# A change to a kernel

A Trainium2 kernel in raw Bass. Each change is traced through the code before it is run; then its result is given, and at the end why.

## The inputs

From the reference program:

~~~python
kernel_name = 'mk_flamingo_gated_d1_seqx_r8_c1d5ba'
~~~

The reference program's inputs, by name, type and shape:

~~~text
x: float32 [16, 128, 128]
ctx_768: float32 [16, 77, 96]
g_xattn: float32 [1]
g_ffn: float32 [1]
L0_xattn_Wq: float32 [128, 128]
L0_xattn_bq: float32 [128]
L0_xattn_Wkv: float32 [256, 96]
L0_xattn_bkv: float32 [256]
L0_xattn_Wo: float32 [128, 128]
L0_xattn_bo: float32 [128]
L0_ffn_Wg: float32 [4, 128, 4]
L0_ffn_bg: float32 [4, 4]
L0_ffn_W1: float32 [4, 128, 512]
L0_ffn_b1: float32 [4, 512]
L0_ffn_W2: float32 [4, 512, 128]
L0_ffn_b2: float32 [4, 128]
~~~

## The kernel

This version passes the check below. Parts that the changes do not touch are left out, as marked.

~~~python
from contextlib import ExitStack
import concourse.bass as bass
from concourse import mybir
P = 128
F32 = mybir.dt.float32
F32R = mybir.dt.float32r
BF16 = mybir.dt.bfloat16
ALU = mybir.AluOpType
ACT = mybir.ActivationFunctionType
AX = mybir.AxisListType
EPS = 1e-5
def flamingo_gated_block(
    nc: bass.Bass,
    x: bass.AP,
    ctx_in: bass.AP,
    g_xattn: bass.AP,
    g_ffn: bass.AP,
    WqT: bass.AP,
    WkvT: bass.AP,
    WoT: bass.AP,
    columns_in: bass.AP,
    bo: bass.AP,
# ... lines 23 to 27 left out
):
    L, B, D = x.shape
    C, _, M = ctx_in.shape
    ROUNDS, _, E = Wg.shape
    F = W1.shape[2]
    H = 16
    DH = D // H
    SCALE = float(DH) ** -0.5
    HQ = 32 // DH
    NQ = P // 32
    N = B * L
    CH = 512
    NC = N // CH
    TC = CH // P
    NF = F // P
    STEPS = ROUNDS * NC
    HM = HQ * M
    ROUTES = [(i,) for i in range(NC)] + [(i, i + 1) for i in range(NC, STEPS, 2)]
    TP = 2 * TC
    UNITS = STEPS * E
    GATE_OPS = 11
    WIDE_OPS = 10
    assert L == P and D == P and H == HQ * NQ and N % CH == 0 and F == NF * P and B % TC == 0 and NC == 4
    assert M <= P and C <= P and TC * M <= CH and F == CH and NF == 4 and STEPS == B
    KC = 3
    NZ = 2
    PAIRS = NQ // NZ
    HP = NZ * HM
    BLOCKS = -(-HP // P)
    rows_of = [min(P, HP - P * k) for k in range(BLOCKS)]
    assert BLOCKS == 5 and HM <= P * KC
    pieces = []
    for z in range(NZ):
# ... lines 61 to 69 left out
    with ExitStack() as stack:
        def sb(name, shape, dt=F32):
            return stack.enter_context(nc.sbuf_tensor(name, shape, dt))
        def sem(name):
            return stack.enter_context(nc.semaphore(name))
        ps = stack.enter_context(nc.psum_tensor("ps", [P, 8, CH], F32))
# ... lines 76 to 79 left out
        before = sb("before", [P, E, E])
        after = sb("after", [P, E, E])
# ... lines 82 to 84 left out
        NCOL = E * NF + E + 3
# ... lines 86 to 139 left out
        def early(name, shape, dt=F32):
            return attention.enter_context(nc.sbuf_tensor(name, shape, dt))
# ... lines 142 to 156 left out
        cw_d = nc.dram_tensor("cw_rows", (2, TP * E, P), F32).ap()
# ... lines 158 to 193 left out
        job_mm = sem("job_mm")
        job_act = sem("job_act")
# ... lines 196 to 205 left out
        wo_done = sem("wo_done")
        x1_done = sem("x1_done")
        wg_split = sem("wg_split")
        zero_done = sem("zero_done")
# ... lines 210 to 228 left out
        y_done = sem("y_done")
        y_read = sem("y_read")
        added = sem("added")
        fin_mm = sem("fin_mm")
        fin_done = sem("fin_done")
        SC = 0
        TB = 4
        YB = 4
        FIN = (6, 7, 6, 7)
        def acc(b):
            return ps[:, 6 + b % 2, :]
        jobs = {}
        last_on = {}
        read_no = {}
        reads_of = {"act": 0, "dve": 0}
        def job(key, reader, bank):
            jobs[key] = (len(jobs), reader, bank, last_on.get(bank))
            last_on[bank] = key
        def reads(key, reader):
            reads_of[reader] += 1
            read_no[key] = reads_of[reader]
        job(("K", 0), "act", 3)
        job(("XN", "a"), "act", 4)
        job(("Q", "a"), "act", 5)
        job(("V", 0), "act", 7)
        job(("XN", "b"), "act", 4)
        job(("Q", "b"), "act", 5)
        job(("XN", "c"), "act", 4)
        job(("K", 1), "dve", 6)
        job(("V", 1), "act", 7)
        job(("Q", "c"), "act", 5)
        job("BO", "dve", 6)
        last_early = dict(last_on)
        XT_AT = (10, 13)
        LG_AT = (13, 15)
        ROUTER_SLOT = 15
        K_AT = {8: 3}
        V_AT = {10: 3}
        XN_AT = {2: 1, 5: 2, 8: 3}
        Q_AT = {2: 1, 5: 2, 9: 3}
        BUSY = set(XN_AT) | set(Q_AT) | set(XT_AT) | set(LG_AT)
        W_LAG = 0
        GROUPS = (0, 4, 8, 10)
        WD_AT = (1, 1)
        turn = [0]
        def next_job(key, reader):
            job(key, reader, TB + turn[0] % 2)
            turn[0] += 1
        for b in range(B):
            c, r = b // TC + 1, b % TC
            next_job(("PT", b, 2), "act")
            next_job(("PT", b, 1), "act")
            if b in XN_AT:
                next_job(("XN", XN_AT[b]), "act")
            if b in XT_AT:
                next_job(("XT", XT_AT.index(b)), "act")
            if b in LG_AT:
                next_job(("LG", LG_AT.index(b)), "router")
            next_job(("PT", b, 0), "act")
            if b in Q_AT:
                next_job(("Q", Q_AT[b]), "act")
            if b in K_AT:
                next_job(("K", K_AT[b]), "act")
            if b in V_AT:
                next_job(("V", V_AT[b]), "act")
            if b == 0:
                job(("V", 2), "dve", 7)
                job(("K", 2), "dve", 6)
                last_early.update({6: ("K", 2), 7: ("V", 2)})
        next_job(("CWT", 0), "cwT")
        next_job(("XT", 2), "act")
        next_job(("CWT", 1), "cwT")
        reads(("K", 0), "act")
        reads(("XN", "a"), "act")
        reads(("Q", "a"), "act")
        reads(("XN", "b"), "act")
        reads(("V", 0), "act")
        reads(("Q", "b"), "act")
        reads(("XN", "c"), "act")
        reads(("Q", "c"), "act")
        reads(("V", 1), "act")
        reads(("K", 1), "dve")
        reads("BO", "dve")
        reads(("V", 2), "dve")
        reads(("K", 2), "dve")
        for b in range(B):
            reads(("PT", b, 2), "act")
            reads(("PT", b, 1), "act")
            if b in XT_AT:
                reads(("XT", XT_AT.index(b)), "act")
            if b in XN_AT:
                reads(("XN", XN_AT[b]), "act")
            if b in Q_AT:
                reads(("Q", Q_AT[b]), "act")
            reads(("PT", b, 0), "act")
            if b in V_AT:
                reads(("V", V_AT[b]), "act")
            if b in K_AT:
                reads(("K", K_AT[b]), "act")
        reads(("XT", 2), "act")
        def moved(eng, key):
            reader, n = jobs[key][1], read_no.get(key)
            if reader == "act":
                eng.wait_ge(job_act, n)
            elif reader == "dve":
                eng.wait_ge(job_dve, n)
            elif reader == "router":
                eng.wait_ge(gate_step, GATE_OPS * key[1] + 2)
            else:
                eng.wait_ge(cwT_moved, key[1] + 1)
        def written(eng, key):
            eng.wait_ge(job_mm, jobs[key][0] + 1)
        def bank(key):
            return ps[:, jobs[key][2], :]
        def probs_read(b):
            return max(jobs[("PT", b, g)][0] for g in range(3)) + 1
        LN = [(0, "a"), (0, "b"), (0, "c"), (0, 1), (0, 2), (0, 3), (1, 0), (1, 1), (1, 2), (1, 3)]
        def batches(part):
            if part == "a":
                return range(0, 1)
            if part == "b":
                return range(1, 2)
            if part == "c":
                return range(2, TC)
            return range(TC * part, TC * (part + 1))
        def part_of(b):
            return "a" if b == 0 else "b" if b == 1 else "c" if b < TC else b // TC
        def measured(norm, part):
            return sum(len(batches(p)) for _, p in LN[:LN.index((norm, part)) + 1])
        def columns(part):
            at = batches(part)[0] % TC
            return slice(at * L, (at + len(batches(part))) * L)
        POOL_LN = {0: (0, 1), 4: (0, 2), 6: (0, 3), 10: (1, 0), 11: (1, 1), 15: (1, 2)}
        NORMALISE = {1: 1}
        NORMALISE_P = {4: 2, 7: 3}
        MOMENTS = {3: (0, 2), 5: (0, 3), 8: (1, 0), 10: (1, 1), 15: (1, 2)}
        SPLIT_X = {10: 0, 13: 1}
        def chunks(q):
            return len(ROUTES[q])
        def LG(q):
            return bank(("LG", q))[:, 0:TC * 2 * E]
        def gate_ops(q):
            return GATE_OPS * min(q, 2) + WIDE_OPS * max(0, q - 2)
        def CWT(q):
            return (bank(("CWT", q)) if q < 2 else ps[:, 7, :])[0:chunks(q) * TC * E, 0:P]
        SP_PIECES = 6
        WP = E * F // 8
        W_AT = (5, 6, 7, 8, 9, 10, 12, 13)
        WIDE_AT = {1: 2, 5: 3}
        LOGITS_AT = {2: 2, 6: 3}
        ROUTER_AT = {2: 2, 6: 3}
        GATE_AT = {2: 2, 6: 3}
        WEIGHTS_AT = {3: 2, 7: 3}
        CWT_AT = {5: 2, 8: 3}
        MOVE_AT = {5: 2, 8: 3}
# ... lines 384 to 394 left out
        def _(sp):
# ... lines 396 to 413 left out
            def place_v(c):
                moved(sp, ("V", c))
                if c == 0:
                    sp.wait_ge(fill_done, 1)
                if c == 1:
                    sp.wait_ge(refill_done, 1)
                if c >= 2:
                    sp.wait_ge(pv_done, TC * (c - 1))
                for z, j, k, row, row_end, m, m_end in pieces[0:SP_PIECES] if c == 0 else pieces:
                    sp.dma_start(v_st[row:row_end, c % 2, k, z, DH * j:DH * (j + 1), :],
                                 v_sb[m:m_end, c, z, DH * j:DH * (j + 1), :]).then_inc(v_ld[c], 16)
# ... lines 425 to 460 left out
        def _(pool):
# ... lines 462 to 475 left out
            def row_heads_from():
                nc.gpsimd.memset(row_head[:, :, :, :, :], 1.0).then_inc(row_step, 1)
                pool.wait_ge(row_step, 1)
                for z in range(NZ):
                    nc.gpsimd.affine_select(out=row_head[:, z, :, :, :], in_=row_head[:, z, :, :, :],
                                            compare_op=ALU.is_ge, fill=0.0, base=(2 * P - HM) * z,
                                            pattern=[[P, KC], [-M, HQ], [0, DH]],
                                            channel_multiplier=1).then_inc(row_step, 1)
            def row_heads_to():
                pool.wait_ge(row_step, 1 + NZ)
                for z in range(NZ):
                    nc.gpsimd.affine_select(out=row_head[:, z, :, :, :], in_=row_head[:, z, :, :, :],
                                            compare_op=ALU.is_ge, fill=0.0, base=M - 1 - (2 * P - HM) * z,
                                            pattern=[[-P, KC], [M, HQ], [0, DH]],
                                            channel_multiplier=-1).then_inc(row_ready, 1)
            def expert_order():
                nc.gpsimd.memset(wg_w[:, :, :], 0.0).then_inc(zero_done, 1)
                nc.gpsimd.memset(before[:, :, :], 1.0).then_inc(order_step, 1)
                nc.gpsimd.memset(after[:, :, :], 1.0).then_inc(order_step, 1)
                pool.wait_ge(order_step, 2)
                nc.gpsimd.affine_select(out=before[:, :, :], in_=before[:, :, :], compare_op=ALU.is_ge, fill=0.0,
                                        base=-1, pattern=[[1, E], [-1, E]], channel_multiplier=0).then_inc(order_ready, 1)
                nc.gpsimd.affine_select(out=after[:, :, :], in_=after[:, :, :], compare_op=ALU.is_ge, fill=0.0,
                                        base=-1, pattern=[[-1, E], [1, E]], channel_multiplier=0).then_inc(order_ready, 1)
            def rstd_of(norm, c):
                n, tt = LN.index((norm, c)) + 1, slice(batches(c)[0], batches(c)[-1] + 1)
                pool.wait_ge(mv_ready, measured(norm, c))
                nc.gpsimd.tensor_scalar(veps[:, tt], mv[:, tt, 1], EPS, None, ALU.add).then_inc(veps_ready, 1)
                pool.wait_ge(veps_ready, n)
                nc.gpsimd.tensor_tensor(rstd[:, tt], veps[:, tt], minus_half[:, tt], ALU.pow).then_inc(rstd_ready, 1)
            def normalise(c):
                pool.wait_ge(rstd_ready, LN.index((1, c)) + 1)
                written(pool, ("XN", "c" if c == 0 else c))
                for b in range(TC * c, TC * (c + 1)):
                    nc.gpsimd.tensor_scalar(xn[:, b, :], x_sb[:, b, :], mv[:, b, 0:1], rstd[:, b:b + 1],
                                            ALU.subtract, ALU.mult).then_inc(x1n_ready, 1)
            headm = head_mask[:, :].unsqueeze(2).to_broadcast([P, HQ, M])
            def normalise_x(c):
                pool.wait_ge(rstd_ready, LN.index((0, c)) + 1)
                pool.wait_ge(xn_ready, TC * c)
                for b in batches(c):
                    nc.gpsimd.tensor_scalar(xn[:, b, :], x_sb[:, b, :], mv[:, b, 0:1], rstd[:, b:b + 1],
                                            ALU.subtract, ALU.mult).then_inc(xn_ready, 1)
            def stage_k(b):
                s, at = b % 2, slice(b * M, b * M + M)
                moved(pool, ("K", b // TC))
                if b == 1:
                    pool.wait_ge(k_stage, 1)
                if b >= 2:
                    pool.wait_ge(scores_done, b - 1)
                nc.gpsimd.tensor_tensor(k_st[:, s, :].rearrange("p (h m) -> p h m", m=M),
                                        kT[:, at].unsqueeze(1).to_broadcast([P, HQ, M]), headm,
                                        ALU.mult).then_inc(k_stage, 1)
            def add_bias(c):
                if c == 0:
                    moved(pool, "BO")
                pool.wait_ge(xn_ready, TC * (c + 1))
                nc.gpsimd.tensor_tensor(x_sb[:, TC * c:TC * (c + 1), :], x_sb[:, TC * c:TC * (c + 1), :],
                                        bo_row[:, :].unsqueeze(1).to_broadcast([P, TC, D]), ALU.add).then_inc(xadd_done, 1)
            def split_w(p):
                s = slice(p * WP, (p + 1) * WP)
                if p == 0:
                    pool.wait_ge(w_hi, 32)
                    pool.wait_ge(moe_ld, 16 * 2)
                nc.gpsimd.tensor_tensor(w1_lo[:, s], w1_in[:, s], w1_hi[:, s].bitcast(F32),
                                        ALU.subtract).then_inc(w_split, 1)
                nc.gpsimd.tensor_tensor(w2_lo[:, s], w2_in[:, s], w2_hi[:, s].bitcast(F32),
                                        ALU.subtract).then_inc(w_split, 1)
# ... lines 544 to 549 left out
            row_heads_to()
            moved(pool, ("V", 0))
            pool.wait_ge(fill_done, 1)
            for z, j, k, row, row_end, m, m_end in pieces[SP_PIECES:]:
                pool.dma_start(v_st[row:row_end, 0, k, z, DH * j:DH * (j + 1), :],
                               v_sb[m:m_end, 0, z, DH * j:DH * (j + 1), :]).then_inc(v_side, 16)
            for b in range(B):
                if b + 2 < B:
                    stage_k(b + 2)
                if b == 0:
                    pool.wait_ge(small_ld, 16)
                    pool.wait_ge(tg_ready, 1)
                    nc.gpsimd.tensor_scalar(bo_in[:, :], bo_in[:, :], tgates[:, 0:1], None, ALU.mult).then_inc(bo_gated, 1)
                if b == 1:
                    nc.gpsimd.memset(v_st[:, 1, :, :, :, :], 0.0).then_inc(refill_done, 1)
# ... lines 565 to 588 left out
        def _(act):
# ... lines 590 to 595 left out
            def move_v(c):
                written(act, ("V", c))
                nc.scalar.activation(v_sb[:, c, :, :, :],
                                     bank(("V", c))[0:M, :].rearrange("m (b z w) -> m z w b", z=NZ, w=HQ * DH),
                                     ACT.Copy).then_inc(job_act, 1)
            def move_k(c):
                written(act, ("K", c))
                if c == 0:
                    act.wait_ge(cols_ld, 16)
                nc.scalar.activation(kT[:, TC * M * c:TC * M * (c + 1)], bank(("K", c))[:, 0:TC * M],
                                     ACT.Identity, bias=bk_c[:, 0:1]).then_inc(job_act, 1)
            def move_xn(c):
                g, at = batches(c)[0] // TC % 2, columns(c)
                written(act, ("XN", c))
                if c == 2:
                    written(act, ("Q", "c"))
                if c == 3:
                    written(act, ("Q", 1))
                nc.scalar.activation(xnT[:, g, at], bank(("XN", c))[:, at], ACT.Copy).then_inc(job_act, 1)
            def stage_q(c):
                g, at = batches(c)[0] // TC % 2, columns(c)
                written(act, ("Q", c))
                if c == 2 or c == 3:
                    act.wait_ge(scores_done, TC * (c - 1))
                nc.scalar.activation(q_st[:, g, at], bank(("Q", c))[:, at], ACT.Identity,
                                     bias=bq_s[:, 0:1], scale=-SCALE).then_inc(job_act, 1)
            def subtract_most(b):
                if b >= 2:
                    act.wait_ge(job_mm, probs_read(b - 2))
                act.wait_ge(least_done[1], b + 1)
                for h in range(2 * HQ, H):
                    q, j = h // HQ, h % HQ
                    t = nc.scalar.activation(below[:, b % 2, h * M:(h + 1) * M], ps[:, SC + q, j * M:(j + 1) * M],
                                             ACT.Identity, scale=-1.0, bias=least[:, b % 2, h:h + 1])
                t.then_inc(below_done[1], 1)
            def exponentials(b, g):
                written(act, ("PT", b, g))
                if b >= 2:
                    act.wait_ge(pv_done, b - 1)
                lo, hi = GROUPS[g], GROUPS[g + 1]
                nc.scalar.activation(probT[:, b % 2, lo:hi, :],
                                     bank(("PT", b, g))[:, 0:(hi - lo) * L].rearrange("p (c l) -> p c l", l=L),
                                     ACT.Exp).then_inc(job_act, 1)
            def move_cur(c):
                if c < NC - 1:
                    written(act, ("XT", c))
                    nc.scalar.activation(cur[:, CH * c:CH * (c + 1)], bank(("XT", c)), ACT.Copy).then_inc(job_act, 1)
                else:
                    act.wait_ge(xt_done, 1)
                    nc.scalar.activation(cur[:, CH * c:CH * (c + 1)], ps[:, 7, :], ACT.Copy).then_inc(cur_ready, 1)
            def gate(q):
                act.wait_ge(gate_step, gate_ops(q + 1))
                n = chunks(q) * TC
                nc.scalar.activation(th[:, 0:n, :], half_d[:, 0:n, :], ACT.Tanh).then_inc(th_done, 1)
            def move_logits(q):
                act.wait_ge(lgw_done, q - 1)
                if q > 2:
                    act.wait_ge(logits_done, q - 2)
                n = chunks(q)
                nc.scalar.activation(lgs[:, 0:n, :], ps[:, 6, 0:n * P].rearrange("p (s l) -> p s l", s=n),
                                     ACT.Copy).then_inc(lgw_moved, 1)
            def move_cwT(q):
                n = chunks(q) * TC * E
                if q < 2:
                    written(act, ("CWT", q))
                else:
                    act.wait_ge(cwT_done, q - 1)
                if q >= 1:
                    act.wait_ge(cw_st, 16 * q)
                nc.scalar.activation(cwT[0:n, :], CWT(q), ACT.Copy).then_inc(cwT_moved, 1)
# ... lines 666 to 682 left out
            for b in range(B):
                c, r = b // TC + 1, b % TC
                exponentials(b, 2)
                if b not in BUSY and b + 1 < B:
                    subtract_most(b + 1)
                exponentials(b, 1)
                if b in XT_AT:
                    move_cur(XT_AT.index(b))
                if b in XN_AT:
                    move_xn(XN_AT[b])
                if b in BUSY and b + 1 < B:
                    subtract_most(b + 1)
                if b in Q_AT:
# ... lines 696 to 703 left out
            def gelu(u, k):
                act.wait_ge(w1_done, NF * u + k + 1)
                if u >= 1:
                    act.wait_ge(lo_done, NF * (u - 1) + k + 1)
                e = u % E
                nc.scalar.activation(g_sb[:, k, :], ps[:, k, :], ACT.Gelu_apprx_tanh,
                                     bias=b1_c[:, e * NF + k:e * NF + k + 1]).then_inc(gelu_done, 1)
            def high(u, k):
                act.wait_ge(gelu_done, NF * u + k + 1)
                if u >= 2:
                    act.wait_ge(y_done, u - 1)
                nc.scalar.activation(h_hi[:, u % 2, k, :], g_sb[:, k, :], ACT.Copy).then_inc(hi_done, 1)
            def hidden(u):
                gelu(u, 0)
                gelu(u, 1)
                high(u, 0)
                gelu(u, 2)
                high(u, 1)
                gelu(u, 3)
                high(u, 2)
                high(u, 3)
# ... lines 725 to 748 left out
        def _(dve):
            def moments(norm, c):
                if norm == 0:
                    dve.wait_ge(x_first if c == "a" else x_second if c == "b" else x_in[batches(c)[0] // TC], 16)
                else:
                    dve.wait_ge(x1_done, TC * (c + 1))
                for b in batches(c):
                    nc.vector.bn_stats(stats[:, b, :], x_sb[:, b, :]).then_inc(bn_step, 1)
                dve.wait_ge(bn_step, measured(norm, c))
                for b in batches(c):
                    nc.vector.bn_aggr(mv[:, b, :], stats[:, b, :]).then_inc(mv_ready, 1)
            def normalise(c):
                dve.wait_ge(rstd_ready, LN.index((0, c)) + 1)
                for b in batches(c):
                    nc.vector.tensor_scalar(xn[:, b, :], x_sb[:, b, :], mv[:, b, 0:1], rstd[:, b:b + 1],
                                            ALU.subtract, ALU.mult).then_inc(xn_ready, 1)
            def stage_k0():
                moved(dve, ("K", 0))
                dve.wait_ge(headmask_ready, 1)
                headm = head_mask[:, :].unsqueeze(2).to_broadcast([P, HQ, M])
                nc.vector.tensor_tensor(k_st[:, 0, :].rearrange("p (h m) -> p h m", m=M),
                                        kT[:, 0:M].unsqueeze(1).to_broadcast([P, HQ, M]), headm,
                                        ALU.mult).then_inc(k_stage, 1)
            def copy_k(c):
                written(dve, ("K", c))
                nc.vector.tensor_scalar(kT[:, TC * M * c:TC * M * (c + 1)], bank(("K", c))[:, 0:TC * M],
                                        bk_c[:, 0:1], None, ALU.add).then_inc(job_dve, 1)
            def copy_v(c):
                written(dve, ("V", c))
                nc.vector.tensor_copy(v_sb[:, c, :, :, :],
                                      bank(("V", c))[0:M, :].rearrange("m (b z w) -> m z w b", z=NZ, w=HQ * DH)).then_inc(job_dve, 1)
            def smallest(b, half):
                two = slice(2 * half, 2 * half + 2)
                scores = ps[:, SC + 2 * half:SC + 2 * half + 2, 0:HM].rearrange("p q (h m) -> p q h m", m=M)
                dve.wait_ge(scores_done, b + 1)
                if b >= 2 and half == 1:
                    dve.wait_ge(below_done[1], b - 1)
                nc.vector.tensor_reduce(least[:, b % 2, :].rearrange("p (q h) -> p q h", q=NQ)[:, two, :], scores, AX.X,
                                        ALU.min).then_inc(least_done[half], 1)
            def subtract(b):
                scores = ps[:, SC:SC + 2, 0:HM].rearrange("p q (h m) -> p q h m", m=M)
                dve.wait_ge(least_done[0], b + 1)
                if b >= 2:
                    dve.wait_ge(job_mm, probs_read(b - 2))
                nc.vector.tensor_tensor(below[:, b % 2, 0:2 * HM].rearrange("p (q h m) -> p q h m", q=2, m=M),
                                        least[:, b % 2, 0:2 * HQ].rearrange("p (q h) -> p q h", q=2).unsqueeze(3)
                                        .to_broadcast([P, 2, HQ, M]), scores, ALU.subtract).then_inc(below_done[0], 1)
            def invert_sums(b):
                dve.wait_ge(pv_done, b + 1)
                if b >= 1:
                    dve.wait_ge(oT_ready, b)
                nc.vector.reciprocal(rT_sb[:, :], acc(b)[:, L:2 * L]).then_inc(rec_done, 1)
            def normalise_o(b):
                dve.wait_ge(rec_done, b + 1)
                if b >= 2:
                    dve.wait_ge(wo_done, b - 1)
                nc.vector.tensor_tensor(oT_sb[:, b % 2, :], acc(b)[:, 0:L], rT_sb[:, :], ALU.mult).then_inc(oT_ready, 1)
            def add_residual(b):
                dve.wait_ge(wo_done, b + 1)
                dve.wait_ge(xadd_done, b // TC + 1)
                nc.vector.scalar_tensor_tensor(out=x1_sb[:, b, :], in0=acc(b)[:, 2 * L:2 * L + D],
                                               scalar=tgates[:, 0:1], in1=x_sb[:, b, :],
                                               op0=ALU.mult, op1=ALU.add).then_inc(x1_done, 1)
            def split_x(i):
                c = i % NC
                if i < NC - 1:
                    moved(dve, ("XT", c))
                elif i == NC - 1:
                    dve.wait_ge(cur_ready, 1)
                else:
                    dve.wait_ge(added, E * (i - NC) + E)
                    dve.wait_ge(w1_done, E * NF * (i - NC + 1))
# ... lines 821 to 825 left out
            def low(u, k):
                dve.wait_ge(hi_done, NF * u + k + 1)
                if u >= 2:
                    dve.wait_ge(y_done, u - 1)
                nc.vector.tensor_tensor(h_lo[:, u % 2, k, :], g_sb[:, k, :],
                                        h_hi[:, u % 2, k, :].bitcast(F32), ALU.subtract).then_inc(lo_done, 1)
            def share(u):
                e, i = u % E, u // E
                dve.wait_ge(y_done, u + 1)
                dve.wait_ge(cwb_ld[i % NC], 16 * (i // NC + 1))
                if u >= 2:
                    dve.wait_ge(added, u - 1)
                nc.vector.scalar_tensor_tensor(out=contrib[:, u % 2, :], in0=ps[:, YB + u % 2, :],
                                               scalar=b2_c[:, e:e + 1], in1=cwb[i % NC][:, e, :],
                                               op0=ALU.add, op1=ALU.mult).then_inc(y_read, 1)
            def add_share(u):
                c = u // E % NC
                cc = cur[:, c * CH:(c + 1) * CH]
                dve.wait_ge(y_read, u + 1)
                if u >= 1:
                    dve.wait_ge(added, u)
                nc.vector.tensor_tensor(cc, cc, contrib[:, u % 2, :], ALU.add).then_inc(added, 1)
            def router(q, parts=("logits", "ranks")):
                t = [gate_ops(q) + (0 if "logits" in parts else 2)]
                def step(ins):
                    t[0] = t[0] + 1
                    ins.then_inc(gate_step, 1)
                def settle():
                    dve.wait_ge(gate_step, t[0])
                r = ROUTES[q][0] // NC
                T = chunks(q) * TC
                ts = slice(0, T)
                bgr = bg_row[:, r * E:(r + 1) * E].unsqueeze(1).to_broadcast([P, T, E])
                if "logits" in parts:
                    if q < 2:
                        written(dve, ("LG", q))
                        dve.wait_ge(router_ld, 16 * 2)
                    else:
                        dve.wait_ge(logits_done, q - 1)
                    if q < 2:
# ... lines 866 to 868 left out
                        step(nc.vector.tensor_tensor(lg[:, ts, :], lg_v[:, :, E:2 * E], lga[:, ts, :], ALU.add))
                    else:
                        lg_v = ps[:, 6 if q < NC else 7, 0:T * 32].rearrange("p (t w) -> p t w", t=T)
                        step(nc.vector.tensor_tensor(lg[:, ts, :], lg_v[:, :, 0:E], bgr, ALU.add))
                if "ranks" not in parts:
                    return
                if q == 0:
                    dve.wait_ge(order_ready, 2)
# ... lines 877 to 899 left out
            def of_chunk(q, tile, i):
                if q < NC:
                    return tile[:, 0:TC, :]
                return tile[:, :, :].rearrange("p (t n) e -> p n t e", n=2)[:, i]
            def weights(q):
                dve.wait_ge(th_done, q + 1)
# ... lines 906 to 918 left out
            HALF = CH // 2
            HT = TC // 2
            def share_half(h):
                u, e, c = UNITS - 1, E - 1, NC - 1
                at = slice(h * HALF, (h + 1) * HALF)
                dve.wait_ge(y_done, u + 1 + h)
                dve.wait_ge(cwb_ld[c], 16 * ROUNDS)
                dve.wait_ge(added, u - 1)
                nc.vector.scalar_tensor_tensor(out=contrib[:, u % 2, at], in0=ps[:, YB + 1 - h, at],
                                               scalar=b2_c[:, e:e + 1], in1=cwb[c][:, e, at],
                                               op0=ALU.add, op1=ALU.mult).then_inc(y_read, 1)
            def add_half(h):
                u = UNITS - 1
                at = slice((NC - 1) * CH + h * HALF, (NC - 1) * CH + (h + 1) * HALF)
                dve.wait_ge(y_read, u + 1 + h)
                dve.wait_ge(added, u)
                nc.vector.tensor_tensor(cur[:, at], cur[:, at], contrib[:, u % 2, h * HALF:(h + 1) * HALF],
                                        ALU.add).then_inc(added, 1)
            def finish_half(h):
                at = slice(TC * (NC - 1) + HT * h, TC * (NC - 1) + HT * (h + 1))
                dve.wait_ge(fin_mm, NC + h)
                nc.vector.scalar_tensor_tensor(
                    out=out_sb[:, at, :], in0=ps[:, FIN[1 - h], 0:HALF].rearrange("p (b d) -> p b d", b=HT),
                    scalar=tgates[:, 1:2], in1=x1_sb[:, at, :], op0=ALU.mult, op1=ALU.add).then_inc(fin_done, 1)
            def finish(c):
                dve.wait_ge(fin_mm, c + 1)
                nc.vector.scalar_tensor_tensor(
                    out=out_sb[:, TC * c:TC * (c + 1), :], in0=ps[:, FIN[c], :].rearrange("p (b d) -> p b d", b=TC),
                    scalar=tgates[:, 1:2], in1=x1_sb[:, TC * c:TC * (c + 1), :],
                    op0=ALU.mult, op1=ALU.add).then_inc(fin_done, 1)
# ... lines 949 to 965 left out
            for b in range(B):
# ... lines 967 to 987 left out
                if b == 0:
                    written(dve, "BO")
                    dve.wait_ge(bo_gated, 1)
                    nc.vector.scalar_tensor_tensor(out=bo_row[:, :], in0=bank("BO")[:, 0:D], scalar=tgates[:, 0:1],
                                                   in1=bo_in[:, :], op0=ALU.mult, op1=ALU.add).then_inc(job_dve, 1)
                    copy_v(2)
# ... lines 994 to 1009 left out
            normalise_o(B - 2)
            weights(1)
            invert_sums(B - 1)
            normalise_o(B - 1)
            low(0, 0)
            low(0, 1)
            split_x(NC - 2)
            low(0, 2)
            low(0, 3)
            add_residual(B - 2)
            for u in range(UNITS):
                i = u // E
                if u + 1 < UNITS:
                    low(u + 1, 0)
                if u >= 1:
                    add_share(u - 1)
                if u == 0:
                    add_residual(B - 1)
                    moments(1, NC - 1)
                if u + 1 < UNITS:
                    low(u + 1, 1)
                if u % E == 0 and E <= u < UNITS - (NC - 1) * E:
                    split_x(i - 1 + NC)
                if u + 1 < UNITS:
                    low(u + 1, 2)
                    low(u + 1, 3)
                if u == 3:
                    split_x(NC - 1)
                if u in ROUTER_AT:
                    router(ROUTER_AT[u])
                if u in WEIGHTS_AT:
                    weights(WEIGHTS_AT[u])
                if u + 1 < UNITS:
                    share(u)
                if u % E == 1 and i > STEPS - NC:
                    finish(i - 1 - (STEPS - NC))
            share_half(0)
            add_half(0)
            share_half(1)
            add_half(1)
            finish_half(0)
            finish_half(1)
        @block.tensor
        def _(pe):
            mm = nc.tensor.matmul
            tr = nc.tensor.transpose
            def claim(key):
                held = jobs[key][3]
                if held is not None:
                    moved(pe, held)
            def warm(out, n):
                for _ in range(n):
                    mm(out, ident[:, :], ident[:, :], start=True, stop=True)
            pe.wait_ge(c_ready, 1)
            def project_k(c):
                key = ("K", c)
                claim(key)
                pe.wait_ge(ctx_ld[c], 16)
                pe.wait_ge(wkv_ld, 16)
                mm(bank(key)[:, 0:TC * M].rearrange("p (b m) -> p b m", b=TC), wkv_t[:, 0, :],
                   ctxT[:, TC * c:TC * (c + 1), :], start=True, stop=True).then_inc(job_mm, 1)
            def transpose_xn(c):
                key = ("XN", c)
                claim(key)
                pe.wait_ge(xn_ready, batches(c)[-1] + 1)
                for b in batches(c):
                    m = tr(bank(key)[:, b % TC * L:(b % TC + 1) * L], xn[:, b, :], ident[:, :])
                m.then_inc(job_mm, 1)
            def project_q(c):
                key = ("Q", c)
                claim(key)
                moved(pe, ("XN", c))
                g, at = batches(c)[0] // TC % 2, columns(c)
                pe.wait_ge(wq_ld, 16)
                mm(bank(key)[:, at], wq_t[:, :], xnT[:, g, at], start=True, stop=True).then_inc(job_mm, 1)
            def begin_v(c, some):
                key = ("V", c)
                claim(key)
                pe.wait_ge(ctx_ld[c], 16)
                pe.wait_ge(wkv_ld, 16)
                for t in some:
                    m = mm(bank(key)[0:M, t * D:(t + 1) * D], ctxT[:, TC * c + t, :], wkv_t[:, 1, :], start=True, stop=True)
                return m
            def project_v(c):
                begin_v(c, range(TC)).then_inc(job_mm, 1)
            def scores(b):
                c, at = b // TC, slice(b % TC * L, b % TC * L + L)
                moved(pe, ("Q", part_of(b)))
                pe.wait_ge(k_stage, b + 1)
                if b >= 1:
                    pe.wait_ge(below_done[0], b)
                    pe.wait_ge(below_done[1], b)
                for q in range(NQ):
                    rows = slice(32 * q, 32 * q + 32)
                    t = mm(ps[:, SC + q, 0:HM], q_st[rows, c % 2, at], k_st[rows, b % 2, :], start=True, stop=True)
                t.then_inc(scores_done, 1)
            def transpose_probs(b, g):
                key = ("PT", b, g)
                claim(key)
                if GROUPS[g] < BLOCKS:
                    pe.wait_ge(below_done[0], b + 1)
                if GROUPS[g + 1] > BLOCKS:
                    pe.wait_ge(below_done[1], b + 1)
                for k in range(GROUPS[g], GROUPS[g + 1]):
                    n, at = rows_of[k % BLOCKS], k // BLOCKS * HP + k % BLOCKS * P
                    o = (k - GROUPS[g]) * L
                    t = tr(bank(key)[0:n, o:o + L], below[:, b % 2, at:at + n], ident[:, :])
                t.then_inc(job_mm, 1)
            def weigh_values(b):
                c = b // TC
                pe.wait_ge(job_act, max(read_no[("PT", b, g)] for g in range(3)))
                if c == 0:
                    pe.wait_ge(v_ld[c], 16 * SP_PIECES)
                    pe.wait_ge(v_side, 16 * (len(pieces) - SP_PIECES))
                else:
                    pe.wait_ge(v_ld[c], 16 * len(pieces))
                if b == 0:
                    pe.wait_ge(row_ready, NZ)
                if b < 2:
                    moved(pe, last_early[6 + b])
                if b >= 2:
                    pe.wait_ge(x1_done, b - 1)
                for k in range(KC):
                    for q in range(NQ):
                        p, z = q // NZ, q % NZ
                        n = rows_of[2 * z + k]
                        mm(acc(b)[32 * q:32 * q + 32, 0:L], v_st[0:n, c % 2, k, z, :, b % TC * PAIRS + p],
                           probT[0:n, b % 2, BLOCKS * p + 2 * z + k, :], start=k == 0, stop=k == KC - 1)
                for k in range(KC):
                    for q in range(NQ):
                        p, z = q // NZ, q % NZ
                        n = rows_of[2 * z + k]
                        t = mm(acc(b)[32 * q:32 * q + 32, L:2 * L], row_head[0:n, z, k, :, :].rearrange("p h d -> p (h d)"),
                               probT[0:n, b % 2, BLOCKS * p + 2 * z + k, :], start=k == 0, stop=k == KC - 1)
                t.then_inc(pv_done, 1)
            def project_o(b):
                pe.wait_ge(oT_ready, b + 1)
                mm(acc(b)[:, 2 * L:2 * L + D], oT_sb[:, b % 2, :], wo_t[:, :], start=True, stop=True).then_inc(wo_done, 1)
            def transpose_x(c):
                if c < NC - 1:
                    claim(("XT", c))
                    into = bank(("XT", c))
                else:
                    into = ps[:, 7, :]
                pe.wait_ge(x1n_ready, TC * (c + 1))
                for t in range(TC):
                    m = tr(into[:, t * L:(t + 1) * L], xn[:, TC * c + t, :], ident[:, :])
                m.then_inc(job_mm if c < NC - 1 else xt_done, 1)
            def logits(q):
                claim(("LG", q))
                pe.wait_ge(wg_split, 2)
                pe.wait_ge(x_split, ROUTES[q][-1] + 1)
                r = ROUTES[q][0] // NC
                wg = wg_s[:, r, :, :].rearrange("p s e -> p (s e)")
                for n, i in enumerate(ROUTES[q]):
                    c = i % NC
                    for t in range(TC):
                        o = LG(q)[:, (n * TC + t) * 2 * E:(n * TC + t + 1) * 2 * E]
                        at = slice(t * P, t * P + P)
                        mm(o, x_hi[:, c, at], wg, start=True, stop=False)
                        m = mm(o, x_lo[:, c, at], wg, start=False, stop=True)
                m.then_inc(job_mm, 1)
            def wide_logits(q):
                pe.wait_ge(wg_split, 3)
                wg = wg_w[:, ROUTES[q][0] // NC, :]
                if q < NC:
                    if q == 2:
                        pe.wait_ge(x1_done, B - 1)
                        moved(pe, ("XT", 2))
                    else:
                        pe.wait_ge(gate_step, gate_ops(q - 1) + 1)
                        pe.wait_ge(cur_ready, 1)
                    for t in range(TC):
                        m = mm(ps[32 * t:32 * t + 32, 6, 0:P], wg, cur[:, CH * q + P * t:CH * q + P * t + P],
                               start=True, stop=True)
                else:
                    pe.wait_ge(added, E * (ROUTES[q][-1] - NC) + E)
                    pe.wait_ge(gate_step, gate_ops(q - 1) + 1)
                    pe.wait_ge(cwT_moved, q)
                    for n, i in enumerate(ROUTES[q]):
                        tokens = cur[:, CH * (i % NC):CH * (i % NC) + CH].rearrange("p (s h l) -> p h s l", s=2, h=2)
                        for h in range(2):
                            at = 32 * (2 * h + n)
                            m = mm(ps[at:at + 32, 6, 0:2 * P].rearrange("p (s l) -> p s l", s=2), wg, tokens[:, h],
                                   start=True, stop=True)
                m.then_inc(lgw_done, 1)
            def transpose_logits(q):
                pe.wait_ge(lgw_moved, q - 1)
                for s in range(chunks(q)):
                    m = tr(ps[:, 6 if q < NC else 7, s * P:(s + 1) * P], lgs[:, s, :], ident[:, :])
                m.then_inc(logits_done, 1)
            def transpose_weights(q):
                n = chunks(q)
                if q < 2:
                    claim(("CWT", q))
                if q == 2:
                    pe.wait_ge(cur_ready, 1)
                pe.wait_ge(cw_ready, q + 1)
                if q >= 3:
                    pe.wait_ge(cwT_moved, q)
                tr(CWT(q), cw[:, 0:n, :, :].rearrange("p i e t -> p (i e t)"),
                   ident[:, :]).then_inc(job_mm if q < 2 else cwT_done, 1)
            def up(u, blocks=range(NF)):
                e, i = u % E, u // E
                c = i % NC
                pe.wait_ge(x_split, i + 1)
                for k in blocks:
                    w = slice(e * F + k * P, e * F + (k + 1) * P)
                    if u >= 1:
                        pe.wait_ge(gelu_done, NF * (u - 1) + k + 1)
                    mm(ps[:, k, :], w1_hi[:, w], x_hi[:, c, :], start=True, stop=False)
                    mm(ps[:, k, :], w1_hi[:, w], x_lo[:, c, :], start=False, stop=False)
                    mm(ps[:, k, :], w1_lo[:, w], x_hi[:, c, :], start=False, stop=True).then_inc(w1_done, 1)
            def down(u):
                e = u % E
                if u >= 2:
                    pe.wait_ge(y_read, u - 1)
                yb = ps[:, YB + u % 2, :]
                for k in range(NF):
                    w = slice((e * NF + k) * D, (e * NF + k + 1) * D)
                    pe.wait_ge(lo_done, NF * u + k + 1)
                    hh, hl = h_hi[:, u % 2, k, :], h_lo[:, u % 2, k, :]
                    mm(yb, w2_hi[:, w], hh, start=k == 0, stop=False)
                    mm(yb, w2_hi[:, w], hl, start=False, stop=False)
                    m = mm(yb, w2_lo[:, w], hh, start=False, stop=k == NF - 1)
                m.then_inc(y_done, 1)
            def down_half(h):
                u, e = UNITS - 1, E - 1
                at = slice(h * (CH // 2), (h + 1) * (CH // 2))
                pe.wait_ge(y_read, u - 1 + h)
                yb = ps[:, YB + 1 - h, at]
                for k in range(NF):
                    w = slice((e * NF + k) * D, (e * NF + k + 1) * D)
                    pe.wait_ge(lo_done, NF * u + k + 1)
                    hh, hl = h_hi[:, u % 2, k, at], h_lo[:, u % 2, k, at]
                    mm(yb, w2_hi[:, w], hh, start=k == 0, stop=False)
                    mm(yb, w2_hi[:, w], hl, start=False, stop=False)
                    m = mm(yb, w2_lo[:, w], hh, start=False, stop=k == NF - 1)
                m.then_inc(y_done, 1)
            def transpose_cur_half(h):
                pe.wait_ge(added, UNITS + h)
                pe.wait_ge(fin_done, NC - 2 + h)
                for t in range(TC // 2):
                    b = TC * (NC - 1) + h * (TC // 2) + t
                    m = tr(ps[:, FIN[1 - h], t * P:(t + 1) * P], cur[:, b * P:(b + 1) * P], ident[:, :])
                m.then_inc(fin_mm, 1)
            def transpose_cur(c):
                pe.wait_ge(added, E * (STEPS - NC + c) + E)
                if c >= 2:
                    pe.wait_ge(fin_done, c - 1)
                for t in range(TC):
                    b = c * TC + t
                    m = tr(ps[:, FIN[c], t * P:(t + 1) * P], cur[:, b * P:(b + 1) * P], ident[:, :])
                m.then_inc(fin_mm, 1)
            warm(bank("BO")[:, 0:P], 7)
            project_k(0)
            begin_v(0, range(0, 1))
            transpose_xn("a")
            begin_v(0, range(1, 2))
            project_q("a")
            begin_v(0, range(2, TC)).then_inc(job_mm, 1)
            transpose_xn("b")
            scores(0)
            project_q("b")
            transpose_xn("c")
            project_k(1)
            project_v(1)
            project_q("c")
            claim("BO")
            pe.wait_ge(bv_wide, 1)
            pe.wait_ge(wo_ld, 16)
            mm(bank("BO")[:, 0:D], bv_w[:, :], wo_t[:, :], start=True, stop=True).then_inc(job_mm, 1)
            for b in range(B):
                c, r = b // TC + 1, b % TC
                if b + 1 < B:
                    scores(b + 1)
                transpose_probs(b, 2)
                transpose_probs(b, 1)
                if b in XN_AT:
                    transpose_xn(XN_AT[b])
                if b in XT_AT:
                    transpose_x(XT_AT.index(b))
                if b in LG_AT:
                    logits(LG_AT.index(b))
                transpose_probs(b, 0)
                if b >= 2:
                    project_o(b - 2)
                if b in Q_AT:
                    project_q(Q_AT[b])
                if b in K_AT:
                    project_k(K_AT[b])
                if b in V_AT:
                    project_v(V_AT[b])
                if b >= 1:
                    weigh_values(b - 1)
                if b == 0:
                    project_v(2)
                    project_k(2)
            pe.wait_ge(w_split, 16)
            for h in range(2):
                pe.wait_ge(below_done[h], B)
            up(0, range(0, 2))
            transpose_weights(0)
            up(0, range(2, NF))
            weigh_values(B - 1)
# ... lines 1315 to 1317 left out
            for u in range(UNITS):
# ... lines 1319 to 1323 left out
                if u == 3:
                    pe.wait_ge(x1_done, B)
                    transpose_x(NC - 1)
                if u in WIDE_AT:
# ... lines 1328 to 1330 left out
                if u in CWT_AT:
                    transpose_weights(CWT_AT[u])
                if u % E == 1 and i > STEPS - NC:
                    transpose_cur(i - 1 - (STEPS - NC))
                if u < 2:
                    moved(pe, last_on[YB + u])
                if u + 1 < UNITS:
                    down(u)
# ... lines 1339 to 1342 left out
_INS = ["x", "ctx_768", "g_xattn", "g_ffn", "WqT", "WkvT", "WoT", "columns", "L0_xattn_bo", "L0_ffn_Wg", "L0_ffn_bg",
        "L0_ffn_W1", "L0_ffn_W2"]
def kernel(**inputs):
    import numpy as _np
    import concourse.bacc as _bacc
    from concourse import mybir as _mybir
    from concourse.bass_utils import run_bass_kernel_spmd as _run
    given = {name: _np.asarray(a) for name, a in inputs.items()}
    D = given["L0_xattn_Wq"].shape[1]
    H = 16
    C = given["ctx_768"].shape[2]
# ... lines 1354 to 1361 left out
    laid["columns"] = _np.concatenate([
        given["L0_ffn_b1"].reshape(-1, P), given["L0_ffn_b2"], given["L0_xattn_bq"][None, :],
        bkv.transpose(1, 0, 2).reshape(2, D)]).T
    nc = _bacc.Bacc("TRN2", target_bir_lowering=False, num_devices=1)
    arrays, args = {}, []
    for name in _INS:
        a = _np.ascontiguousarray(laid[name])
        arrays[f"in_{name}_dram"] = a
        args.append(nc.dram_tensor(f"in_{name}_dram", a.shape, _mybir.dt.from_np(a.dtype), kind="ExternalInput").ap())
    args.append(nc.dram_tensor("out_0_dram", laid["x"].shape, _mybir.dt.float32, kind="ExternalOutput").ap())
    flamingo_gated_block(nc, *args)
    r = _run(nc, [arrays], core_ids=[0])
    return _np.ascontiguousarray(_np.asarray(r.results[0]["out_0_dram"]).transpose(1, 0, 2))
~~~

## The check

Each version is built for the chip and then run in the instruction-level simulator with its race detector on. The run must end, and the outputs must be finite and agree with the reference within bounds. A version can fail by a data race, a semaphore race, a deadlock, NaN or inf, wrong values, a read of memory that it has not written, or a refusal by the build. The simulator fills memory that was never written with NaN and refuses most reads of bytes that still belong to an earlier tile.

## Change 1, to the kernel above

~~~diff
--- before.py
+++ after.py
@@ -1057,6 +1057,19 @@
                 held = jobs[key][3]
                 if held is not None:
                     moved(pe, held)
+            def behind_short_group(key):
+                held = jobs[key][3]
+                return held is not None and held[0] == "PT" and held[2] == 2
+            def quarters(key):
+                if behind_short_group(key):
+                    yield 2
+                    yield 3
+                    claim(key)
+                    yield 0
+                    yield 1
+                else:
+                    claim(key)
+                    yield from range(TC)
             def warm(out, n):
                 for _ in range(n):
                     mm(out, ident[:, :], ident[:, :], start=True, stop=True)
@@ -1070,9 +1083,10 @@
                    ctxT[:, TC * c:TC * (c + 1), :], start=True, stop=True).then_inc(job_mm, 1)
             def transpose_xn(c):
                 key = ("XN", c)
-                claim(key)
                 pe.wait_ge(xn_ready, batches(c)[-1] + 1)
-                for b in batches(c):
+                if c in ("a", "b", "c"):
+                    claim(key)
+                for b in batches(c) if c in ("a", "b", "c") else (TC * c + j for j in quarters(key)):
                     m = tr(bank(key)[:, b % TC * L:(b % TC + 1) * L], xn[:, b, :], ident[:, :])
                 m.then_inc(job_mm, 1)
             def project_q(c):
@@ -1105,14 +1119,15 @@
                 t.then_inc(scores_done, 1)
             def transpose_probs(b, g):
                 key = ("PT", b, g)
-                claim(key)
+                if g == 2:
+                    claim(key)
                 if GROUPS[g] < BLOCKS:
                     pe.wait_ge(below_done[0], b + 1)
                 if GROUPS[g + 1] > BLOCKS:
                     pe.wait_ge(below_done[1], b + 1)
-                for k in range(GROUPS[g], GROUPS[g + 1]):
+                for j in range(GROUPS[3] - GROUPS[2]) if g == 2 else quarters(key):
+                    k, o = GROUPS[g] + j, j * L
                     n, at = rows_of[k % BLOCKS], k // BLOCKS * HP + k % BLOCKS * P
-                    o = (k - GROUPS[g]) * L
                     t = tr(bank(key)[0:n, o:o + L], below[:, b % 2, at:at + n], ident[:, :])
                 t.then_inc(job_mm, 1)
             def weigh_values(b):
@@ -1146,13 +1161,9 @@
                 pe.wait_ge(oT_ready, b + 1)
                 mm(acc(b)[:, 2 * L:2 * L + D], oT_sb[:, b % 2, :], wo_t[:, :], start=True, stop=True).then_inc(wo_done, 1)
             def transpose_x(c):
-                if c < NC - 1:
-                    claim(("XT", c))
-                    into = bank(("XT", c))
-                else:
-                    into = ps[:, 7, :]
+                into = bank(("XT", c)) if c < NC - 1 else ps[:, 7, :]
                 pe.wait_ge(x1n_ready, TC * (c + 1))
-                for t in range(TC):
+                for t in quarters(("XT", c)) if c < NC - 1 else range(TC):
                     m = tr(into[:, t * L:(t + 1) * L], xn[:, TC * c + t, :], ident[:, :])
                 m.then_inc(job_mm if c < NC - 1 else xt_done, 1)
             def logits(q):
~~~

### Trace

1. The hunks, in order.
 - New `behind_short_group` and `quarters` read `jobs[key][3]`, the earlier holder of the bank. `quarters` yields 2, 3, then calls `claim`, then yields 0, 1 when that holder is a `("PT", b, 2)`. Otherwise it claims first and yields 0 to 3.
 - `transpose_xn`: the claim moves after the `xn_ready` wait. Integer parts loop through `quarters`. Banks 4 and 5, `job_act`, `job_mm`.
 - `transpose_probs`: group 2 claims at once; groups 0 and 1 loop through `quarters`, and `o = j * L`. Banks 4 and 5, `below`, `below_done`.
 - `transpose_x`: the claim for c < 3 moves into `quarters`, after the `x1n_ready` wait.

2. Does the generator run its claim at the right point? `quarters` is lazy. The `for` body emits the transposes for 2 and 3 before the generator resumes and calls `claim(key)`, which emits `moved(pe, held)`. The transposes for 0 and 1 follow. The inner generator in `transpose_xn` resumes in the same way. No claim is lost: the ordinary branch claims before its first yield, and the "a", "b", "c" parts and group 2 claim directly.

3. Are the key types safe? `held` may be `None`, a tuple, or the string "BO". `held[0]` of "BO" is "B", which is unequal to "PT", so `held[2]` is not reached. For `("XN", 1)` the test `held[0] == "PT"` also guards the index. The names resolve, since `quarters` closes over `behind_short_group`, `claim` and `TC`.

4. Indices. L = 128 and CH = 512, so TC = 4. `GROUPS = (0, 4, 8, 10)`: groups 0 and 1 have four blocks, matching four quarters, and group 2 has two. For g = 1, j = 3 gives k = 7 and o = 384; the old form gave (7 - 4) * 128 = 384. For g = 2, j = 1 gives k = 9 and o = 128. The same blocks land at the same columns; only their order changes.

5. Which jobs take the early branch? `next_job` alternates banks 4 and 5.
 - b = 0: PT(0,2) on bank 4, PT(0,1) on 5, PT(0,0) on 4. The holder before PT(0,0) is PT(0,2), so it takes the early branch.
 - b = 1: PT(1,2) on 5, PT(1,1) on 4, PT(1,0) on 5, again behind PT(1,2).
 - b = 2: PT(2,2) on 4, PT(2,1) on 5, XN(1) on 4 behind PT(2,2), which is early. PT(2,0) is on 5 behind PT(2,1), so it claims in full.
 - b = 13: XT(1) sits behind PT(13,2), so it is early; LG sits behind PT(13,1); PT(13,0) sits behind XT(1).
 - b = 15, last: LG(1) sits behind PT(15,2), but `logits` still claims plainly; PT(15,0) sits behind PT(15,1).
The branch is therefore live from the first batch.

6. Can quarters 2 and 3 overwrite bytes still wanted? PT(0,2) wrote only columns 0 to 255 of bank 4, and its reader takes `bank(("PT", b, g))[:, 0:(hi - lo) * L]`, also 0 to 255. The holder before it was waited for by PT(0,2)'s own `claim`, earlier on the same PE queue. No byte of columns 256 to 511 is pending, so the bytes are disjoint and the values would stay right.

7. Are the two accesses to the bank ordered, though the bytes differ? The reader is `exponentials(0, 2)` on ScalarE: it waits on `written(act, ("PT", 0, 2))`, then reads bank 4 columns 0 to 255 over all 128 partitions. The writer is PT(0,0), j = 2 and 3, on TensorE, writing bank 4 columns 256 to 511 over up to 128 partitions. Between PT(0,2) and that write, PE meets these waits:
 - PT(0,1): its claim concerns bank 5, held by `("Q", "c")`, an earlier ScalarE read. Its other waits are `below_done[0] >= 1` and `below_done[1] >= 1`, both passed before any probabilities are read.
 - PT(0,0), g = 0: `GROUPS[0] < BLOCKS` gives `below_done[0] >= 1`; `GROUPS[1] > BLOCKS` is 4 > 5, false.
None of these depends on `exponentials(0, 2)`. The only wait that does, `moved(pe, ("PT", 0, 2))`, now comes after j = 2 and 3.

8. Could another chain order them? At b = 1, PT(1,1) claims PT(0,0), so PE waits for `exponentials(0, 0)`. That precedes `exponentials(1, 2)` on ScalarE and says nothing about the latter's completion. `scores(2)` waits for `below_done` at 2, traced before PT(1,2). At b = 2, `transpose_xn(1)` waits for `xn_ready`, driven by VectorE or Pool normalisation, with no link in the printed lines to `exponentials(2, 2)`. No chain closes it.

9. What does the chip say of this pair? The Trainium skill, PSUM page, states that a TensorE write and a ScalarE read on one bank and 32-partition quadrant at once raise `PSUM_COLLISION`, also when the columns are disjoint, and that the reader may get wrong data. Its rule is to guard by bank and quadrant, not by address. Both accesses cover the same quadrants. An overlap is likely: after PT(0,2) completes, ScalarE starts its 256-column Exp while PE has only four transposes of PT(0,1) before returning to bank 4.

10. Does the rest of the kernel keep banks apart? `down_half` puts its halves in `YB + 1 - h`, so PE writes bank 4 while VectorE reads bank 5; `FIN[1 - h]` does likewise. `scores` waits for both `below_done` semaphores. The moved claim is the departure from that pattern.

11. Remaining places. In-group order 2, 3, 0, 1 still ends with `t.then_inc(job_mm, 1)` on the last transpose, and the same page says matmuls complete in program order, so `written` covers all four. Job counts are unchanged, so semaphore values match. The removed early claims only loosen PE, and moving a wait past another on the same queue adds no cycle: the claimed reads by ScalarE need only earlier PE jobs. No accumulation group is open in banks 4 and 5 while these transposes run, so the cleared written bits harm none.

12. Weighing. Values, deadlock, semaphore counts and indices close. What stays open is PE writing the upper half of bank 4 or 5 while ScalarE reads the lower half, with no semaphore between them, from batch 0 onward. The forecast is a data race of the PSUM bank-conflict kind, first at PT(0,0) against `exponentials(0, 2)`. The remaining doubt is whether the detector judges by bank or only by bytes.

Verdict before the run: it fails with a data race (chance of passing: 17 in 100).

### Result

The version failed with a data race.

~~~text
PsumBankConflict: PSUM bank conflict (core 0): Activation READ(ps) and the earlier PE WRITE(ps) both use PSUM bank 4, partitions 0-31, and nothing orders them: the earlier instruction is PE instruction #41 and engine Activation is only synchronized with PE instructions through #35.
Prior Instruction I-4354 :  PE Matmult out=[dt.float32@ps_set+2432:[[4096, 128], [1, 128]]] in=[dt.float32@ident_set:[[128, 128], [1, 128]], dt.float32@below_set+384:[[2464, 128], [1, 128]]] start_tensor_calc=True stop_tensor_calc=True is_transpose=True tile_size=(128, 128) tile_position=(0, 0) 
Current Instruction I-435 : ACT Activation wait:S[job_mm]>=12 out=[dt.float32@probT_set+1024:[[2560, 128], [1, 256]]] in=[dt.float32@ps_set+2048:[[4096, 128], [1, 256]], 0, 1, 0] func=ActivationFunctionType.Exp  update:S[job_act]++1
~~~

## Why change 1 failed

Another version passed the same check. Against the failing version (the hunks that bear on the fault; 2 others are left out):

~~~diff
--- before.py
+++ after.py
@@ -1057,19 +1057,6 @@
                 held = jobs[key][3]
                 if held is not None:
                     moved(pe, held)
-            def behind_short_group(key):
-                held = jobs[key][3]
-                return held is not None and held[0] == "PT" and held[2] == 2
-            def quarters(key):
-                if behind_short_group(key):
-                    yield 2
-                    yield 3
-                    claim(key)
-                    yield 0
-                    yield 1
-                else:
-                    claim(key)
-                    yield from range(TC)
             def warm(out, n):
                 for _ in range(n):
                     mm(out, ident[:, :], ident[:, :], start=True, stop=True)
@@ -1083,10 +1070,9 @@
                    ctxT[:, TC * c:TC * (c + 1), :], start=True, stop=True).then_inc(job_mm, 1)
             def transpose_xn(c):
                 key = ("XN", c)
+                claim(key)
                 pe.wait_ge(xn_ready, batches(c)[-1] + 1)
-                if c in ("a", "b", "c"):
-                    claim(key)
-                for b in batches(c) if c in ("a", "b", "c") else (TC * c + j for j in quarters(key)):
+                for b in batches(c):
                     m = tr(bank(key)[:, b % TC * L:(b % TC + 1) * L], xn[:, b, :], ident[:, :])
                 m.then_inc(job_mm, 1)
             def project_q(c):
@@ -1119,20 +1105,23 @@
                 t.then_inc(scores_done, 1)
             def transpose_probs(b, g):
                 key = ("PT", b, g)
-                if g == 2:
-                    claim(key)
+                claim(key)
+                if g == 2 and b >= 3:
+                    pe.wait_ge(x1_done, b - 2)
                 if GROUPS[g] < BLOCKS:
                     pe.wait_ge(below_done[0], b + 1)
                 if GROUPS[g + 1] > BLOCKS:
                     pe.wait_ge(below_done[1], b + 1)
-                for j in range(GROUPS[3] - GROUPS[2]) if g == 2 else quarters(key):
-                    k, o = GROUPS[g] + j, j * L
+                for k in range(GROUPS[g], GROUPS[g + 1]):
                     n, at = rows_of[k % BLOCKS], k // BLOCKS * HP + k % BLOCKS * P
+                    o = (k - GROUPS[g]) * L
                     t = tr(bank(key)[0:n, o:o + L], below[:, b % 2, at:at + n], ident[:, :])
                 t.then_inc(job_mm, 1)
             def weigh_values(b):
                 c = b // TC
                 pe.wait_ge(job_act, max(read_no[("PT", b, g)] for g in range(3)))
+                if b + 1 < B:
+                    moved(pe, ("PT", b + 1, 2))
                 if c == 0:
                     pe.wait_ge(v_ld[c], 16 * SP_PIECES)
                     pe.wait_ge(v_side, 16 * (len(pieces) - SP_PIECES))
@@ -1272,7 +1265,7 @@
                     b = c * TC + t
                     m = tr(ps[:, FIN[c], t * P:(t + 1) * P], cur[:, b * P:(b + 1) * P], ident[:, :])
                 m.then_inc(fin_mm, 1)
-            warm(bank("BO")[:, 0:P], 7)
+            warm(ps[:, 7, P:2 * P], 7)
             project_k(0)
             begin_v(0, range(0, 1))
             transpose_xn("a")
~~~

The failing `quarters` yields 2 and 3 before `claim(key)` whenever the bank's earlier holder is a `("PT", b, 2)`.

At b = 0, PT(0,2), PT(0,1) and PT(0,0) take banks 4, 5 and 4. ScalarE's read of PT(0,2) is job index 11, hence `S[job_mm]>=12`, and covers `ps_set+2048`, 256 columns. PE's write at `ps_set+2432` is column 384 of bank 4, fed from `below_set+384`: quarter 3 of PT(0,0). Its columns differ from those read, but bank and partitions are the same.

ScalarE's wait covers PE only through #35, likely the last transpose of PT(0,2). PE waits for that read only at `moved(pe, held)`, now emitted after quarter 3. Neither order is enforced. In the earlier passing kernel, `claim(key)` at the head of `transpose_probs` protected the pair.

The repair deletes `quarters` and puts `claim(key)` back ahead of every transpose in `transpose_probs` and `transpose_xn`; its lines for `transpose_x` are not printed. It also adds waits in `transpose_probs` for b >= 3 and in `weigh_values`, and moves the warm-up, but none of these stands between the pair at b = 0. The restored claim is a cure.

The deciding rule is the PSUM page's: guard by bank and quadrant, not by address; the message applies the same rule. A chip would be harmed when the two overlap: the page measured `PSUM_COLLISION` and wrong reads for a TensorE write against a ScalarE read, disjoint columns included (this kernel: not run on a chip).

The trace in hindsight. Step 7 decided it, with the bank rule of step 9: the first pair it named, PT(0,0) against `exponentials(0, 2)`, is the message's pair, at j = 3.

Step 11 overstates: "the claimed reads by ScalarE need only earlier PE jobs". `exponentials(b, 1)` is queued behind `subtract_most(b + 1)` for b not in `BUSY`, which waits for `least_done[1]`, a VectorE semaphore, at its own argument plus 1. The race finding does not rest on it.

The result settles the doubt of step 12: the check judges by bank and partitions. Step 8's absence of another chain rested on printed lines, with part of the ScalarE code left out; the message confirms it for the pair at b = 0. The message does not cover the later early branches, such as XN(1) behind PT(2,2).

To carry over. When a change delays a bank's claim because the new columns are disjoint from those still being read, check for a semaphore between the other engine's read and the TensorE write per PSUM bank and quadrant, not per column.
